# A change to a kernel

A Trainium2 kernel in Tile. Each change is traced through the code before it is run; then its result is given, and at the end why.

## The inputs

The reference program's inputs, by name, type and shape:

~~~text
x: float32 [4096, 256]
adj: float32 [4096, 4096]
L0_gnn_W: float32 [256, 256]
L0_gnn_b: float32 [256]
L0_gnn_a: float32 [8, 64]
L1_gnn_weight: float32 [256, 256]
L1_gnn_bias: float32 [256]
L2_gnn_W1: float32 [64, 256]
L2_gnn_W2: float32 [64, 64]
L2_gnn_W3: float32 [64, 256]
L2_gnn_U1: float32 [2, 256, 256]
L2_gnn_U2: float32 [2, 256, 256]
L2_gnn_ln_g: float32 [256]
L2_gnn_ln_b: float32 [256]
L3_gnn_W: float32 [512, 256]
L3_gnn_b: float32 [256]
~~~

## The kernel

This version passes the check below. Parts that the changes do not touch are left out, as marked.

~~~python
import math
from contextlib import ExitStack
import concourse.bass as bass
import concourse.tile as tile
from concourse import mybir
from concourse._compat import with_exitstack
from concourse.masks import make_identity
F32 = mybir.dt.float32
I32 = mybir.dt.int32
F32R = mybir.dt.float32r
BF16 = mybir.dt.bfloat16
FP8 = mybir.dt.float8e4
# ... lines 13 to 19 left out
DRAM = bass.MemoryType.DRAM
P = 128
# ... lines 22 to 36 left out
class Net:
    def __init__(self, ctx, tc, args, out):
        self.ctx, self.tc, self.nc, self.out = ctx, tc, tc.nc, out
        self.__dict__.update(args)
        self.N, self.D = self.x.shape
        self.NB = self.N // P
        assert self.D == 256 and self.N % 1024 == 0 and self.N <= 4096
# ... lines 44 to 106 left out
    def adj_space(self):
        N, NB = self.N, self.NB
        pool = self.ctx.enter_context(self.tc.tile_pool(name="adjs", bufs=1, space=DRAM))
        self.IT = min(1024, N)
        self.nad = pool.tile([N // self.IT, P, NB, self.IT], U8, name="nad")
        self.adjs = pool.tile([self.NB, P, self.NB, P], F32, name="adjs")
    def keep(self, pool, a, b, g, G=8):
# ... lines 114 to 122 left out
        for part in (slice(0, k), slice(k + 1, G)):
            if part.start < part.stop:
                nc.sync.dma_start(to[:, part, :], a[:, part, :].bitcast(F32))
    def adj_product(self, pool, ps, b, rhs, bufs=3, G=4):
        nc = self.nc
        for g in range(self.NB // G):
# ... lines 129 to 134 left out
            yield
    def bytes_of(self, pool, b, G=8):
        nas = []
        for g in range(self.NB // G):
            na = pool.tile([P, G, self.IT], U8, name="na", bufs=2 * (self.NB // G))
            self.nc.scalar.dma_start(na, self.nad[b * P // self.IT, :, g * G:(g + 1) * G, :])
            nas.append(na)
# ... lines 142 to 156 left out
    def layer0(self):
        nc, tc, NB, D, N = self.nc, self.tc, self.NB, self.D, self.N
        H, C = 8, 32
        C1 = C + 1
        IT = min(1024, N)
# ... lines 162 to 164 left out
        with ExitStack() as ctx:
            pool = ctx.enter_context(tc.tile_pool(name="l0", bufs=1))
            dram = ctx.enter_context(tc.tile_pool(name="l0d", bufs=1, space=DRAM))
# ... lines 168 to 171 left out
            lpd = dram.tile([H, N], F32, name="lpd")
            def row_logits(t, h, it):
                nc.gpsimd.dma_start(t, bass.AP(tensor=lpd.tensor, offset=lpd.offset + h * N + it * IT, ap=[[0, P], [1, IT]]))
# ... lines 175 to 179 left out
            zd = dram.tile([NB, P, H, C1], F32, name="zd")
            yd = dram.tile([NB, P, D // 2], F32, name="yd")
            gmd = dram.tile([2, P, NB, H // 2, 6 * C1], BF16, name="gmd")
            def early_mask(work, part):
                if part == 0:
                    nc.sync.dma_start(gm0, gmd[0, :, 0:8, 0])
                two = slice(2 * part, 2 * part + 2)
# ... lines 187 to 189 left out
                yield
# ... lines 191 to 195 left out
                yield
# ... lines 197 to 222 left out
            for half in range(2):
                for it in range(N // IT):
# ... lines 225 to 275 left out
                    if not half:
                        nc.gpsimd.dma_start(yd[i0:i0 + Q].rearrange("b p d -> p b d"), y)
                        continue
# ... lines 279 to 281 left out
                    for q in range(0, Q, 2):
# ... lines 283 to 285 left out
                        later.append(xs)
# ... lines 287 to 296 left out
    def factors0(self, wp, work, ps, both, nlc, fac):
# ... lines 298 to 302 left out
        for i, v in enumerate((lc, nlc, lp)):
# ... lines 304 to 334 left out
    def sums0(self, both, nlc, fac, lpd, nad, zd, gmd, then, early_mask):
        nc, tc, NB, D, N = self.nc, self.tc, self.NB, self.D, self.N
# ... lines 337 to 339 left out
        IT = min(1024, N)
        with ExitStack() as ctx:
# ... lines 342 to 369 left out
            for b in range(0, NB, 2):
                two = slice(b, b + 2)
# ... lines 372 to 426 left out
            def factored(b):
# ... lines 428 to 433 left out
                yield
                gb = work.tile([P, H, 3, 2 * C1], BF16, name="gb")
                nc.scalar.copy(gb[:, :, 0, :], v)
                yield
                nc.vector.tensor_sub(v, v, gb[:, :, 0, :])
                nc.scalar.copy(gb[:, :, 1, :], v)
                yield
# ... lines 441 to 444 left out
                yield
# ... lines 446 to 465 left out
            def closed(b, q, pz):
# ... lines 467 to 471 left out
                nc.vector.tensor_scalar(self.deg[:, b + q:b + q + 1], zt[:, 1, 0, C:C1], -1.0, float(N),
# ... lines 473 to 506 left out
    def general0(self, fac, zd, gmd, gm0):
# ... lines 508 to 513 left out
        with ExitStack() as ctx:
# ... lines 515 to 558 left out
            with tc.For_i(0, NB, Q) as i0:
                pens = []
                for g in range(NB // G):
# ... lines 562 to 567 left out
                    pens.append(t)
# ... lines 569 to 669 left out
    def attention_weights(self, psum):
# ... lines 671 to 676 left out
        yield
# ... lines 678 to 682 left out
    def layer1(self):
        nc, tc, NB, D, X = self.nc, self.tc, self.NB, self.D, self.X
        with self.ctx1 as ctx:
# ... lines 686 to 690 left out
            with tc.manual_schedule(engines={ET.PE, ET.Activation, ET.DVE, ET.Pool, ET.SP}):
                setup = self.attention_weights(psum)
                next(setup)
                for g in range(NB // 4):
# ... lines 695 to 711 left out
                    else:
                        ahead.append(self.adj_part(work, nas, 0, g - 4))
# ... lines 714 to 720 left out
            for b in range(NB):
                ps = psum.tile([P, 512], F32, name="ps_adj")
                now, ahead = ahead, None
                for g, a in enumerate(now):
                    self.keep(work, a, b, g)
                    for k in range(8):
                        jc = g * 8 + k
                        nc.tensor.matmul(ps, a[:, k, :], XD[:, jc].rearrange("p s d -> p (s d)"),
                                         start=(jc == 0), stop=(jc == NB - 1))
                if b + 1 < NB:
                    ahead = self.adj_pieces(work, nas, b + 1)
                xb = X[:, b:b + 1, :]
                nc.vector.tensor_add(xb[:, 0], xb[:, 0], ps[:, :D])
                nc.vector.tensor_add(xb[:, 0], xb[:, 0], ps[:, D:])
                nc.vector.tensor_add(xb[:, 0], xb[:, 0], row)
                self.layernorm(pool, xb, xb)
                nc.gpsimd.dma_start(self.xd[b, :, 0, :], xb[:, 0])
    def layer2(self):
        nc, tc, NB, D, X, N = self.nc, self.tc, self.NB, self.D, self.X, self.N
        A = 64
        HALF = N // 2
        with ExitStack() as ctx:
            self.ctx3 = ExitStack()
            rows2 = self.ctx3.enter_context(tc.tile_pool(name="l2", bufs=1))
            pool = ctx.enter_context(tc.tile_pool(name="l2s", bufs=1, side="right"))
            work = ctx.enter_context(tc.tile_pool(name="l2w", bufs=2, side="right"))
            psum = self.psum2 = self.ctx3.enter_context(tc.tile_pool(name="l2ps", bufs=2, space=PSUM))
            ps1 = self.ps2 = self.ctx3.enter_context(tc.tile_pool(name="l2ps1", bufs=1, space=PSUM))
            dram = ctx.enter_context(tc.tile_pool(name="l2d", bufs=1, space=DRAM))
            xo = self.xo
            wt = pool.tile([P, 2, 2, D], F32, name="wt")
            wkq = self.wkq
            es = [rows2.tile([P, 4096], F32, name=f"e{i}") for i in range(3)]
            affine = pool.tile([P, D], F32, name="affine")
            rdeg = pool.tile([P, NB], F32, name="rdeg")
            nc.vector.tensor_scalar_add(rdeg, self.deg, 1.0)
            nc.vector.reciprocal(rdeg, rdeg)
            start = pool.tile([P, 2], I32, name="start")
            nc.vector.memset(start[:, 0:1], LEAST_BITS)
            nc.vector.memset(start[:, 1:2], LEAST_BITS | 1 << (FREE_BITS - 1))
            ones = pool.tile([P, 1], F32, name="ones")
            nc.vector.memset(ones, 1.0)
            kT = rows2.tile([P, N], F32R, name="kT")
            consts = [math.log(math.sqrt(2 * math.pi) / N), *QUANTILE, -FEW, 0.5 * N, 14.0, 0.75, 0.5, 400.0, CENTRAL[1], -400.0]
            cs = pool.tile([P, len(consts)], F32, name="cs")
            for i, v in enumerate(consts):
                nc.vector.memset(cs[:, i:i + 1], v)
            spread = pool.tile([P, NB], F32, name="spread")
            hvar = pool.tile([P, NB], F32, name="hvar")
            rsp = pool.tile([P, NB], F32, name="rsp")
            qsp = pool.tile([P, NB], F32, name="qsp")
            lnr = pool.tile([P, NB], F32, name="lnr")
            Zs = pool.tile([P, NB], F32, name="Zs")
            above = pool.tile([P, NB], F32, name="above")
            cuts = pool.tile([P, NB], F32, name="cuts")
            hids = pool.tile([P, NB], F32, name="hids")
            ties = pool.tile([P, NB], F32, name="ties")
            M = N // 256
            T = N // 512
            tin = pool.tile([P, NB, T], BF16, name="tin")
            tto = pool.tile([P, NB, T], BF16, name="tto")
            qd = dram.tile([P, 2, N], F32, name="qd")
            xd = self.xd
            pd = dram.tile([NB, P, D], F32, name="pd")
# ... lines 785 to 790 stand in the diff
                return bass.ds(b, 1)
            def held(step, b, n):
                src = X if step else es[1].rearrange("p (b d) -> p b d", d=D)
                b = b if step else b % 16
                return src[:, b:b + n, :].rearrange("p q (c m) -> p q c m", c=2)
            def keys(step, src):
                ws, _, qs = es
                kr = ws[:, 0:NB * (A + 1)].rearrange("p (b m) -> p b m", m=A + 1)
                kept = work.tile([P, 2048], F32, name="v", bufs=1)
                mom = kept[:, :2 * A + 1]
                mom1 = kept[:A, 136:265]
                id2 = kept[:A, 272:400].rearrange("p (s m) -> p s m", s=2)
                sums = kept[A:A + 1, 400:528].rearrange("p (s m) -> p s m", s=2)
                qps = [t[A:, c:c + 1024].rearrange("p (s m) -> p s m", s=2) for t, c in ((kept, 1024), (ws, 3072))]
                for s in range(2):
                    nc.vector.tensor_copy(id2[:, s, :], self.ident[:A, :A])
                nc.vector.tensor_copy(mom1[:, :A], self.ident[:A, :A])
                nc.vector.memset(kr[:, :, A:A + 1], 1.0)
                for g in range(NB // 4):
                    yield
                    xT = held(step, 4 * g, 4)
                    pl = psum.tile([P, 2, 512], F32, name="ps_logit", bufs=2)
                    for c in range(2):
                        for q in range(4):
                            nc.tensor.transpose(pl[:, c, q * P:(q + 1) * P], src[:, 4 * g + q, c * P:(c + 1) * P], self.ident)
                    nc.scalar.copy(xT.rearrange("p q c m -> p c q m"), pl.rearrange("p c (q m) -> p c q m", q=4))
                    cols = slice(g * 512, (g + 1) * 512)
                    pk = psum.tile([P, 512], F32, name="ps_tp")
                    for c in range(2):
                        nc.tensor.matmul(pk, wkq[:, c].rearrange("p t m -> p (t m)"), xT[:, :, c, :],
                                         start=(c == 0), stop=(c == 1))
                    nc.vector.tensor_copy(qs[:A, cols], pk[:A, :])
                    nc.scalar.copy(qs[A:, cols], pk[A:, :])
                    qp = qps[g % 2]
                    nc.scalar.copy(qp[:, 0].bitcast(F32R), pk[A:, :])
                    nc.vector.tensor_sub(qp[:, 1].bitcast(F32R), qs[A:, cols], qp[:, 0])
                    pr = psum.tile([P, 512], F32, name="ps_tp")
                    for q in range(4):
                        nc.tensor.transpose(pr[:, q * A:(q + 1) * A], qs[:A, g * 512 + q * P:g * 512 + (q + 1) * P],
                                            self.ident[:A, :A])
                    nc.vector.tensor_copy(kr[:, 4 * g:4 * g + 4, :A],
                                          pr[:, :4 * A].rearrange("p (q m) -> p q m", q=4))
                    for t in range(2):
                        nc.sync.dma_start(qd[t * A:(t + 1) * A, :, cols], qp)
                for b in (16, 18):
                    project(step, b)
                pm = ps1.tile([P, 512], F32, name="ps_r")
                for b in range(NB):
                    nc.tensor.matmul(pm[:A + 1, :A + 1], kr[:, b, :], kr[:, b, :], start=(b == 0), stop=(b == NB - 1))
                nc.vector.tensor_scalar_mul(mom1[:, A:], pm[:A, :A + 1], 1.0 / N)
                nc.vector.tensor_copy(sums[:, 0], pm[A:A + 1, :A])
                nc.vector.tensor_scalar_mul(sums[:, 1], sums[:, 0], -1.0 / N / N)
                pc = psum.tile([P, 512], F32, name="ps_tp")
                nc.tensor.matmul(pc[:, :2 * A + 1], id2.rearrange("p s m -> p (s m)"), mom1, start=True, stop=True)
                nc.vector.tensor_copy(mom, pc[:, :2 * A + 1])
                minus = kept[:A, 130:131]
                nc.vector.tensor_scalar_mul(minus, mom[:A, 2 * A:], -1.0)
                for c in range(N // 1024):
                    cols = slice(c * 1024, (c + 1) * 1024)
                    nc.scalar.activation(kT[:A, cols], qs[:A, cols], AF.Identity, bias=minus)
                    nc.vector.scalar_tensor_tensor(kT[A:, cols], qs[:A, cols], mom[:A, 2 * A:], kT[:A, cols].bitcast(F32),
# ... lines 852 to 883 left out
            def product(q, out, sums):
                e2 = out.rearrange("p (c n) -> p c n", n=1024)
                for c in range(HALF // 512):
                    pl = psum.tile([P, 2, 512], F32, name="ps_logit", bufs=2)
                    for s in range(2):
                        for t in range(2):
                            nc.tensor.matmul(pl[:, s, :], q[:, t, :], kT[:, (2 * c + s) * 512:(2 * c + s + 1) * 512],
                                             start=(t == 0), stop=(t == 1))
                    nc.scalar.activation(e2[:, c], pl.rearrange("p s n -> p (s n)"), AF.Exp, accum_out=sums[:, c:c + 1])
                    yield
# ... lines 894 to 898 left out
            def evaluate(name, e, c, bufs=1):
                S = small(name, bufs=bufs)
                junk = work.tile([P, N], BF16, name="v", bufs=1)
# ... lines 902 to 907 left out
            def scores(b, q):
                zp = small("zp", HALF // 512, bufs=2)
                yield from product(q, es[b % 3][:, :N], zp)
                zj = small("zj", HALF // 512)
                nc.scalar.activation(zj, zp, AF.Identity, accum_out=Zs[:, b:b + 1])
            def guessed(step, b):
                above = ABOVE[step]
                e = es[b % 3][:, :N]
# ... lines 916 to 918 left out
                if step == 0:
                    nc.scalar.activation(t, Z, AF.Ln, scale=(1 - TOP_P) / N)
# ... lines 921 to 925 left out
                else:
                    nc.scalar.activation(t, Z, AF.Ln, scale=1 / N)
# ... lines 928 to 934 left out
                yield
# ... lines 936 to 958 left out
                if b < 2:
                    for k in range(4):
                        rest(k)
                    junk = work.tile([P, N], BF16, name="v", bufs=1)
                    nc.vector.scalar_tensor_tensor(junk, e, c1, e, op0=ALU.is_ge, op1=ALU.mult, accum_out=S1)
                else:
                    fs = small("fs", 4)
                    for s in range(2):
                        for i, f in ((0, AF.Relu), (2, AF.Sign)):
# ... lines 968 to 971 left out
                            yield
# ... lines 973 to 979 left out
                if step == 0:
                    yield c2, low, far, thr
# ... lines 982 to 987 left out
                yield c, lows, far, thr, pm, gw, sq
# ... lines 989 to 997 left out
            def nucleus(step, b, c, low, far, thr, pm=None, gw=None, sq=None, parts=()):
                e = es[b % 3][:, :N]
# ... lines 1000 to 1011 left out
                yield
                sb = small("sb", 2)
                cand = small("cand", M * 8, 1)
                for s in range(2):
# ... lines 1016 to 1018 left out
                                                   accum_out=sb[:, s:s + 1])
                    for k in range(M // 2):
                        j = s * (M // 2) + k
                        nc.vector.max(cand[:, 8 * j:8 * j + 8], v[:, k * 256:(k + 1) * 256])
                    yield
                c8 = cand.rearrange("p (j k) -> p j k", k=8)
                nc.vector.tensor_reduce(hids[:, b:b + 1], c8[:, :, 7], AX.X, ALU.max)
                top = small("top", TOPS, 1)
                rest = small("rest", M * 8, 1)
                left = cand
                for k in range(TOPS // 8):
                    nc.vector.max(top[:, 8 * k:8 * k + 8], left)
                    if k + 1 < TOPS // 8:
                        nc.vector.match_replace(rest, top[:, 8 * k:8 * k + 8], left, -1.0)
                        left = rest
                yield
                bef = small("bef", TOPS + 1, 1)
                nc.vector.tensor_scalar(bef[:, 0:1], Z, sb[:, 0:1], sb[:, 1:2], op0=ALU.subtract, op1=ALU.subtract)
                nc.gpsimd.tensor_copy(above[:, b:b + 1], bef[:, 0:1])
                nc.vector.tensor_tensor_scan(bef[:, 1:], ones.to_broadcast([P, TOPS]), top, bef[:, 0:1],
                                             op0=ALU.mult, op1=ALU.add)
                tmp = small("tmp", TOPS, 1)
                cut, K = cuts[:, b:b + 1], ties[:, b:b + 1]
                nc.vector.scalar_tensor_tensor(tmp, bef[:, :TOPS], thr, top, op0=ALU.is_ge, op1=ALU.mult)
                nc.vector.tensor_reduce(cut, tmp, AX.X, ALU.max)
                kept = small("kept", TOPS, 1)
                nc.vector.tensor_scalar(kept, bef[:, :TOPS], thr, None, op0=ALU.is_lt)
                nc.vector.scalar_tensor_tensor(tmp, top, cut, kept, op0=ALU.is_equal, op1=ALU.mult, accum_out=K)
                r = small("inv", bufs=3)
                least = small("least")
                nc.vector.scalar_tensor_tensor(tmp, top, 1.0, kept, op0=ALU.mult, op1=ALU.mult, accum_out=r)
                nc.gpsimd.tensor_scalar(least, Z, 1e-12, None, op0=ALU.mult)
                nc.gpsimd.tensor_scalar(r, r, bef[:, 0:1], least, op0=ALU.add, op1=ALU.max)
                nxt = small("nxt")
                nc.vector.tensor_scalar(tmp, top, cut, 1e30, op0=ALU.is_le, op1=ALU.mult)
                nc.vector.tensor_tensor(tmp, tmp, top, ALU.max)
                nc.vector.tensor_reduce(nxt, tmp, AX.X, ALU.min)
                nc.vector.tensor_tensor(nxt, nxt, hi, ALU.min)
                nc.vector.tensor_scalar(rest, cand, cut, None, op0=ALU.is_equal)
                with nc.allow_low_precision(reason="counts up to 16"):
                    nc.vector.tensor_reduce(tin[:, b, :], rest.rearrange("p (j k) -> p j k", k=16), AX.X, ALU.add)
                nc.vector.tensor_tensor_scan(tto[:, b, :], ones.to_broadcast([P, T]), tin[:, b, :], 0.0,
                                             op0=ALU.mult, op1=ALU.add)
                edge = small("edge", T)
                nc.vector.tensor_scalar(edge, tto[:, b, :], K, nxt, op0=ALU.is_gt, op1=ALU.mult)
                nc.vector.tensor_scalar(edge, edge, cut, None, op0=ALU.max)
                yield
                for j in range(T):
                    ec = e[:, j * 512:(j + 1) * 512]
                    nc.vector.scalar_tensor_tensor(ec, ec, edge[:, j:j + 1], ec, op0=ALU.is_ge, op1=ALU.mult)
                    if j in parts:
                        yield
                nc.vector.reciprocal(r, r)
                return r
            def reload(src, a, b):
                for k in range(a, b, 4):
                    to = min(k + 4, b)
                    nc.sync.dma_start(XD[:, k:to].bitcast(F32), src[k:to].rearrange("b p s d -> p b s d"))
# ... lines 1077 to 1082 stand in the diff
                            r2 = exact_nucleus(e2, Z)
                            if step == 1:
                                finish(b, whole(closing(b, attention(e2), r2, bases(b))))
                            else:
                                store(b, attention(e2), r2)
                    with tc.If(nc.values_load(row[:, NB - 1:NB], min_val=0, max_val=1) == 0):
                        e2, Z = exact_scores(NB - 1, e)
                        nc.vector.tensor_copy(r, exact_nucleus(e2, Z))
                    if step == 1:
                        reload(xtd, 0, NB - 4)
                        for ps, b, g, first in made:
                            if first:
                                nc.tensor.matmul(ps, kT[:, :P], XD[:, 0].rearrange("p s d -> p (s d)"),
                                                 start=False, stop=True)
                        for i, (ps, b, g, first) in enumerate(made):
                            a = kT[:, i % 8 * 512:i % 8 * 512 + 512].rearrange("p (k i) -> p k i", k=4)
                            times(ps, piece(step, b, g, a), g, first)
            def settled():
                ok = work.tile([P, NB], F32, name="okay", bufs=1)
                tmp = work.tile([P, NB], F32, name="okt", bufs=1)
                nc.vector.tensor_scalar(tmp, Zs, 1e30, None, op0=ALU.is_lt)
                nc.vector.scalar_tensor_tensor(ok, Zs, 1e-20, tmp, op0=ALU.is_gt, op1=ALU.mult)
                nc.vector.scalar_tensor_tensor(ok, cuts, 0.0, ok, op0=ALU.is_gt, op1=ALU.mult)
                nc.vector.tensor_tensor(tmp, hids, cuts, ALU.is_lt)
                nc.vector.tensor_mul(ok, ok, tmp)
                nc.vector.tensor_scalar_mul(tmp, Zs, TOP_P)
                nc.vector.tensor_tensor(tmp, above, tmp, ALU.is_lt)
                nc.vector.tensor_mul(ok, ok, tmp)
                nc.vector.tensor_sub(tto, tto, ties.unsqueeze(2).to_broadcast([P, NB, T]))
                nc.vector.tensor_sub(tin, tto, tin)
                flat = lambda t: t.rearrange("p b m -> p (b m)")
                nc.vector.tensor_scalar(flat(tto), flat(tto), 0.0, None, op0=ALU.is_gt)
                nc.vector.scalar_tensor_tensor(flat(tto), flat(tin), 0.0, flat(tto), op0=ALU.is_lt, op1=ALU.mult)
                nc.vector.tensor_reduce(tmp, tto, AX.X, ALU.max)
                nc.vector.scalar_tensor_tensor(ok, tmp, 0.0, ok, op0=ALU.is_equal, op1=ALU.mult)
                yield
                pt = psum.tile([P, 512], F32, name="ps_tp")
                nc.tensor.transpose(pt[:NB, :P], ok, self.ident)
                each = work.tile([NB, 1], F32, name="each", bufs=1)
                nc.vector.tensor_reduce(each, pt[:NB, :P], AX.X, ALU.min)
                yield
                pt = psum.tile([P, 512], F32, name="ps_tp")
                nc.tensor.transpose(pt[:1, :NB], each, self.ident[:NB, :NB])
                row = work.tile([1, NB + 1], I32, name="row", bufs=1)
                nc.vector.tensor_copy(row[:, :NB], pt[:1, :NB])
                nc.vector.tensor_reduce(row[:, NB:], pt[:1, :NB], AX.X, ALU.min)
                nc.scalar.dma_start(rowd, row)
                return rowd
            def exact_scores(b, e):
                q = work.tile([P, 2, P], F32R, name="q", bufs=2)
                nc.sync.dma_start(q.bitcast(F32), qd[:, :, bass.ds(b * P, P)])
                for c in range(N // 512):
                    pl = bank()
                    for t in range(2):
                        nc.tensor.matmul(pl, q[:, t, :], kT[:, c * 512:(c + 1) * 512], start=(t == 0), stop=(t == 1))
                    nc.scalar.copy(e[:, c * 512:(c + 1) * 512], pl)
                nb = work.tile([P, 1], F32, name="nb", bufs=1)
                nc.vector.tensor_reduce(nb, e, AX.X, ALU.max)
# ... lines 1141 to 1144 left out
            def exact_nucleus(e, Z):
# ... lines 1146 to 1148 left out
                junk = work.tile([P, N], BF16, name="v", bufs=1)
# ... lines 1150 to 1170 left out
                sums = work.tile([P, N // CH], F32, name="sums", bufs=1)
                before = -1.0
                for c in range(N // CH):
# ... lines 1174 to 1208 left out
            def diffusion(step, b):
                pr = ps1.tile([P, 512], F32, name="ps_r")
                yield from self.adj_product(work, pr, b, lambda jc: XD[:, jc])
# ... lines 1212 to 1223 left out
            def diffused(step, b, pr, xb):
                dif = work.tile([P, 2, D], F32, name="dif", bufs=1)
                if step == 1:
                    nc.scalar.mul(dif.rearrange("p s d -> p (s d)"), pr, rdeg[:, at(b)])
                    yield
# ... lines 1229 to 1232 left out
                yield
                nc.vector.scalar_tensor_tensor(dif[:, 0], pr[:, :D], rdeg[:, at(b)], dif[:, 1], op0=ALU.mult, op1=ALU.add)
                nc.gpsimd.tensor_add(xb[:, 0], xb[:, 0], dif[:, 0])
            def keep(step, b, xb):
                if step == 1:
                    yield
# ... lines 1239 to 1242 left out
                yield
                nc.vector.tensor_sub(part[:, 1], xb[:, 0], part[:, 0].bitcast(F32))
                yield
# ... lines 1246 to 1255 left out
            def whole(steps):
                while True:
# ... lines 1258 to 1274 left out
            def project(step, b):
                two = slice(b, b + 2)
# ... lines 1277 to 1287 left out
                else:
                    xT = held(step, b, 2)
# ... lines 1290 to 1292 left out
                                         start=(c == 0), stop=(c == 1))
                nth = (b - 16) % NB // 2
                ring = [es[2][:, i + nth % 4 * 512:i + nth % 4 * 512 + 512].rearrange("p (q d) -> p q d", d=D)
                        for i in (0, 2048)] if step and 2 <= nth <= 12 else ()
                xb = ring[0] if ring else work.tile([P, 2, D], F32, name="xb", bufs=2)
                if step == 0:
                    nc.scalar.copy(XD[:, two, 0, :], pl[:, :, :D])
                    nc.scalar.copy(xb, pl[:, :, D:])
                    nc.vector.tensor_sub(XD[:, two, 1, :], pl[:, :, :D], XD[:, two, 0, :].bitcast(F32))
                    nc.scalar.dma_start(rows(pd[two]), xb)
                    xs = work.tile([P, 2, D], F32, name="part", bufs=1)
                    nc.gpsimd.tensor_add(xs, X[:, two, :], affine.unsqueeze(1).to_broadcast([P, 2, D]))
                    nc.gpsimd.dma_start(rows(xd[two, :, 1, :]), xs)
                else:
                    nc.sync.dma_start(xb, rows(xd[two, :, 0, :]))
                    nc.scalar.copy(X[:, two, :], pl[:, :, :D])
                    xs = ring[1] if ring else work.tile([P, 2, D], F32, name=("part", "dif")[b // 2 % 2], bufs=1)
                    nc.scalar.copy(xs, pl[:, :, D:])
                    nc.gpsimd.tensor_add(xb, xb, xs)
                    nc.gpsimd.dma_start(rows(xd[two, :, 0, :]), xb)
            def store(b, pa, r):
                h = work.tile([P, 1, D], F32, name="h", bufs=3)
                nc.scalar.mul(h[:, 0], pa[:, :D], r)
                nc.scalar.dma_start(xad[at(b)].rearrange("o p d -> (o p) d"), h[:, 0])
            def closing(b, pa, r, xb, queue=nc.scalar):
                h = work.tile([P, 1, D], F32, name="h", bufs=3)
                hb = h[:, 0]
                nc.scalar.mul(hb, pa[:, :D], r)
                nc.gpsimd.tensor_add(hb, hb, xb[:, 0])
                yield
                self.layernorm(work, h, h, nc.gpsimd)
                nc.gpsimd.tensor_mul(hb, hb, affine)
                nc.gpsimd.tensor_add(hb, hb, xb[:, 1])
                yield
                self.layernorm(work, h, h, nc.gpsimd)
                yield
                queue.dma_start(xo[at(b), :, 0].rearrange("o p d -> (o p) d"), hb)
                return h
            def ahead3(b, h, pz, last=False, queue=nc.scalar):
                part = XD[:, b] if last else work.tile([P, 2, D], F32, name="part", bufs=1).bitcast(F32R)
                nc.scalar.copy(part[:, 0], pz[:, D:])
                nc.scalar.copy(h[:, 0], pz[:, :D])
                nc.vector.tensor_sub(part[:, 1], pz[:, D:], part[:, 0].bitcast(F32))
                yield
                if not last:
                    queue.dma_start(xtd[at(b)].rearrange("o p s d -> (o p) s d"), part.bitcast(F32))
                queue.dma_start(xo[at(b), :, 1].rearrange("o p d -> (o p) d"), h[:, 0])
            def finish(b, h, last=False):
                whole(ahead3(b, h, weighted(turned(h[:, 0], bank()), bank()), last))
            def weights(step):
                ut, queue = ((self.u1t, nc.sync), (self.u2t, nc.gpsimd))[step]
                for i in range(2):
                    queue.dma_start(wt[:, :, i], ut[1 - i].rearrange("(c p) m -> p c m", p=P))
                queue.dma_start(affine, row_broadcast((self.ln_b, self.ln_g)[step], D))
            def piece(step, b, g, a=None):
                if a is None:
                    a = work.tile([P, 4, P], F32R, name="adj_piece", bufs=3)
                nc.sync.dma_start(a.bitcast(F32), self.adjs[b, :, 4 * g:4 * g + 4, :])
# ... lines 1351 to 1356 stand in the diff
                    nc.tensor.matmul(ps, a[:, k, :], XD[:, jc].rearrange("p s d -> p (s d)"),
                                     start=(first and k == 0), stop=(jc == NB - 1))
            def partly(ps, b, g):
                a = piece(0, b, g)
                for k in range(4):
# ... lines 1362 to 1373 stand in the diff
                    yield
            weights(0)
            for step in range(2):
                nc.scalar.preload_act_table_set("natural_log_exp_and_others")
                if step == 0:
                    found = keys(0, X)
                found = whole(found)
                whole(scores(0, queries(0)))
                spreads(step, *found)
                guess = drained(guessed(step, 0))
                rs, edge = {}, nucleus(step, 0, *guess)
                if step == 1:
                    whole(scores(1, queries(1)))
                    guess = drained(guessed(step, 1))
                if step == 0:
                    firsts = [ps1.tile([P, 512], F32, name=name) for name in ("ps_a", "ps_r")]
                for b in range(0, NB, 2):
                    if b == 16 and step == 0:
                        whole(scores(1, queries(1)))
                        guess = drained(guessed(step, 1))
                    if edge:
                        v = result(edge)
                        if v is not None:
                            rs[0], edge = v, None
                    if b > 2:
                        project(step, (b + 16) % NB)
                    if b >= 16 and step == 0:
                        for row in range(2):
                            partly(firsts[row], row, (b // 2 - 4) % 8)
                if step == 0:
                    weights(1)
                else:
                    for k in range(2):
                        nc.gpsimd.dma_start(wt[:, :, k], self.w3[k * D:(k + 1) * D].rearrange("(c p) m -> p c m", p=P))
                if step == 0:
                    xb = base(step, 0)
                    whole(diffused(step, 0, firsts[0], xb))
                    whole(keep(step, 0, xb))
                    pr = firsts[1]
                aTs = [turn(es[0], g) for g in range(2)]
                q = queries(2)
                if step == 0:
                    xb = base(step, 1)
                xc, pa, done, guessing = None, None, {}, iter(())
                usual = (0, 0, 2, 1, 2, 1, 2, 0) if step == 0 else (0, 0, 2, 1, 1, 2, 1, 1)
                dd = 2 + step
                rows_of = (xfd, xtd)[step]
                banks, made = {}, []
                if step == 0:
                    freed = {(-1, 4): (0, 4), (-1, 5): (4, 7), (-1, 6): (7, 10), (-1, 7): (10, 14), (0, 0): (14, 18),
                             (0, 1): (18, 21), (0, 2): (21, 23), (0, 3): (23, 25), (0, 4): (25, 27), (0, 5): (27, 28)}
                else:
                    freed = {(-1, 5): (4, 7), (-1, 6): (7, 10), (-1, 7): (10, 13), (0, 0): (13, 16), (0, 1): (16, 18),
                             (0, 2): (18, 20), (0, 3): (20, 22), (0, 4): (22, 24), (0, 5): (0, 2), (0, 6): (2, 4),
                             (1, 1): (24, 26), (1, 2): (26, 28)}
                if step == 0:
                    todo = [(k, g) for g in range(7) for k in range(3)]
                else:
                    todo = [(k, g) for g in (1, 2, 3, 4, 5, 0, 6) for k in range(2)]
                    todo += [(2, g) for g in (1, 0, 2, 3, 4, 5, 6)]
                    todo += [(3, 0), (4, 1), (3, 1), (4, 0), (3, 2), (4, 2), (3, 3), (4, 3), (3, 4), (4, 4),
                             (3, 5), (4, 5), (3, 6), (4, 6)]
                five = {ET.PE, ET.Activation, ET.DVE, ET.Pool, ET.SP}
                with tc.manual_schedule(engines=five):
                    for b in range(NB - 1):
# ... lines 1439 to 1452 left out
                        for s in range(8):
                            if s == 0:
                                if b:
                                    if step == 0:
                                        store(b - 1, pa, rs.pop(b - 1))
                                    else:
                                        close = closing(b - 1, pa, rs.pop(b - 1), xc, queue=nc.gpsimd)
                                        next(close)
                                if b + dd - 1 < NB and (b or step == 0):
                                    difs = diffused(step, b + dd - 1, pr, xb)
                                    next(difs)
                                    kept = keep(step, b + dd - 1, xb)
                                pa = ps1.tile([P, 512], F32, name="ps_a")
                                guessing = guessed(step, b + 2) if ahead else iter(())
                            if s < 2 and ahead:
                                next(score)
                                next(score)
                                if s == 1:
                                    next(score, None)
                            if step == 1 and b - 2 in done:
                                if s == 2:
                                    pl = psum.tile([P, 2, 512], F32, name="ps_logit", bufs=2)
                                    xT = turned(done[b - 2][:, 0], pl[:, 0])
                                elif s == 3:
                                    pz = weighted(xT, pl[:, 1])
                            if b + dd == NB and s == 2 - (step == 0):
                                pairs = psum.tile([P, 2, 512], F32, name="ps_logit", bufs=2)
                                third = ps1.tile([P, 512], F32, name="ps_r")
                                banks.update({0: pairs[:, 0], 1: pairs[:, 1], 2: third})
                            for _ in range(pieces[s]):
                                next(beside)
                            if (b + dd - NB, s) in freed:
                                reload(rows_of, *freed[b + dd - NB, s])
                            gather(pa, aTs.pop(0), s)
                            if s == 3 and step == 1 and b - 2 in done:
                                put = ahead3(b - 2, done.pop(b - 2), pz, queue=nc.gpsimd)
                                next(put)
                            if s in (1, 3, 7) and close:
                                v = result(close)
                                if s == 7:
                                    done[b - 1] = v
                            if s in (2, 4, 6) and kept:
                                result(kept)
                            if s == 6 and put:
                                whole(put)
                            if s == 2 and ahead and b + 3 < NB:
                                q = queries(b + 3)
                            if s == 6:
                                if b + dd < NB:
                                    xb = base(step, b + dd)
                                if step == 1:
                                    xc = bases(b, nc.gpsimd)
                            if 2 <= s < 7 and ahead:
                                if s == 2:
                                    next(guessing)
                                guess = next(guessing)
                            elif s == 7:
                                whole(guessing)
                            if s < 6:
# ... lines 1512 to 1517 stand in the diff
                                row = settled()
                                next(row)
                            if s < 6:
                                aTs.append(turn(es[b % 3], s + 2))
                            elif ahead:
                                aTs.append(turn(es[(b + 1) % 3], s - 6))
                            if s > 5 and not ahead:
                                if s == 6:
                                    next(row)
                                    next(edge)
                                else:
                                    row = result(row)
                                    rs[b + 1] = whole(edge)
                        if b + dd < NB:
                            pr = result(beside)
                        if b + dd == NB - 1:
                            beside = early(step, todo, banks, made)
                            next(beside)
                    b = NB - 1
                    if step == 1:
                        banks.update({3: pl[:, 0], 4: pl[:, 1]})
                    r = rs.pop(b)
                    if step == 0:
                        store(b - 1, pa, rs.pop(b - 1))
                        whole(beside)
                    else:
                        close = closing(b - 1, pa, rs.pop(b - 1), xc)
                        next(close)
                        for _ in range(6):
                            next(beside)
                flag = nc.values_load(row[:, NB:], min_val=0, max_val=1)
# ... lines 1549 to 1557 stand in the diff
                        whole(keep(1, k, sums[k]))
                    pa = ps1.tile([P, 512], F32, name="ps_a")
                    aTs = [turn(es[b % 3], 0)]
                    found = keys(1, X)
                    next(found)
                    for g in range(8):
                        if g < 7:
                            aTs.append(turn(es[b % 3], g + 1))
                        gather(pa, aTs.pop(0), g)
                        to = min(4 * g + 4, NB - 1)
                        nc.sync.dma_start(X[:, 4 * g:to, :], xad[4 * g:to].rearrange("b p d -> p b d"))
                        if g > 1:
                            next(found)
                    nc.scalar.mul(X[:, b, :], pa[:, :D], r)
                    continue
                with tc.manual_schedule(engines=five):
                    nas = [t[:, i * 2048:(i + 1) * 2048].bitcast(U8).rearrange("p (k i) -> p k i", k=8)
                           for t in (es[2], es[0]) for i in range(2)]
                    self.load_bytes(nas, 0, 0)
                    xb = bases(b)
                    h = done.pop(b - 2)
                    xT = turned(h[:, 0], bank())
                    pa = ps1.tile([P, 512], F32, name="ps_a")
                    aTs = [turn(es[b % 3], 0)]
                    for g in range(8):
                        if g < 7:
                            aTs.append(turn(es[b % 3], g + 1))
                        if g in (0, 6):
                            put = ahead3(b - 2 + g // 6, h, weighted(xT, bank()))
                        if g in (3, 5, 7):
                            next(beside)
                        gather(pa, aTs.pop(0), g)
                        if g in (2, 4):
                            k = NB - 5 + g // 2
                            reload(xtd, k, k + 1)
                        if g == 3:
                            lasts = []
                            for k in range(2):
                                two = work.tile([P, 2, P], F32R, name="q", bufs=2)
                                nc.sync.dma_start(two.bitcast(F32),
                                                  self.adjs[2 * k:2 * k + 2, :, NB - 1, :].rearrange("b p i -> p b i"))
                                lasts += [two[:, 0], two[:, 1]]
                        if g in (0, 3):
                            next(close)
                        if g in (1, 7):
                            whole(put)
                        if g == 5:
                            h = whole(close)
                            xT = turned(h[:, 0], bank())
                    close = closing(b, pa, r, xb)
                    ps = ps1.tile([P, 512], F32, name="ps_a")
                    a = [kT[:, i * 1024:(i + 1) * 1024].rearrange("p (k i) -> p k i", k=8) for i in range(4)]
                    def product(i):
                        for jc in range(8 * i, 8 * i + 8 - (i == 3)):
                            nc.tensor.matmul(ps, a[i][:, jc % 8, :], XD[:, jc].rearrange("p s d -> p (s d)"),
                                             start=(jc == 0), stop=False)
                    next(close)
                    next(close)
                    self.cast3(nas, 5, a, nc.scalar)
# ... lines 1617 to 1624 left out
                    for k in range(5):
                        t = piece(1, k, 7)
                        times(banks[k], t, 7, ks=range(3))
                    lasts.append(t[:, 3])
# ... lines 1629 to 1638 left out
                    for t, to in zip(lasts + [a[3][:, 7]], [banks[k] for k in range(5)] + [ps]):
# ... lines 1640 to 1643 left out
                self.early3 = [banks[k] for k in range(5)] + [ps]
# ... lines 1645 to 1648 left out
    def cast3(self, nas, b, pieces, engine=None):
        nc = self.nc
        at = b * P % self.IT
        for g, (a, na) in enumerate(zip(pieces, nas)):
# ... lines 1653 to 1756 left out
~~~

## The check

Each version is built for the chip and then run in the instruction-level simulator with its race detector on. The run must end, and the outputs must be finite and agree with the reference within bounds. A version can fail by a data race, a semaphore race, a deadlock, NaN or inf, wrong values, a read of memory that it has not written, or a refusal by the build. The simulator fills memory that was never written with NaN and refuses most reads of bytes that still belong to an earlier tile. Tile gives a tile its slot at its first write; tiles of one tag take their slots in the order in which the code first writes them, while other ready work may be reordered; a deadlock over slots is found when the kernel is built. The race detector takes semaphore waits and drains, with what follows from them, as order. Queue order serves between TensorE's matmuls and transposes, except in the row-tile case below; on another engine it does not order a compute instruction's write after an earlier compute instruction's read, whatever the distance. It also counts as data races, when nothing orders them, two engines on one PSUM bank and 32-partition quadrant, reads included; two matmuls from different row tiles of one tiling mode into one bank and quadrant; and two Pool instructions in which different Q7 cores both read or both write the same 16 partitions, the cores being counted from each operand's start partition. A wait on an engine's compute instruction covers its earlier compute instructions. Most reads of SBUF or PSUM bytes last written under another tensor's name are refused, padding included.

## Change 1, to the kernel above

~~~diff
--- before.py
+++ after.py
@@ -785,6 +785,7 @@
             xad = dram.tile([NB, P, D], F32, name="xad")
             xfd = dram.tile([NB, P, 2, D], F32, name="xfd")
             xtd = dram.tile([NB, P, 2, D], F32, name="xtd")
+            kd = dram.tile([N // 512, P, 512], F32, name="kd")
             rowd = dram.tile([1, NB + 1], I32, name="rowd")
             XD = self.XD
             def at(b):
@@ -1077,6 +1078,8 @@
             def mend(step, row, flag, e, r, made=()):
                 spare = es[(NB - 2) % 3][:, :N]
                 with tc.If(flag == 0):
+                    for i in range(N // 512):
+                        nc.sync.dma_start(kT[:, i * 512:(i + 1) * 512].bitcast(F32), kd[i])
                     with tc.For_i(0, NB - 1, 1) as b:
                         with tc.If(nc.values_load(row[:, at(b)], min_val=0, max_val=1) == 0):
                             e2, Z = exact_scores(b, spare)
@@ -1351,6 +1354,9 @@
                 if step == 1 and b // 4 == g:
                     nc.gpsimd.tensor_sub(a[:, b % 4, :], a[:, b % 4, :].bitcast(F32), self.ident)
                 return a
+            def key_slot(i):
+                i = i % 8 * 512
+                return kT[:, i:i + 512].rearrange("p (k i) -> p k i", k=4)
             def times(ps, a, g, first=False, ks=range(4)):
                 for k in ks:
                     jc = 4 * g + k
@@ -1362,12 +1368,17 @@
                     nc.tensor.matmul(ps, a[:, k, :], XD[:, 4 * g + k].rearrange("p s d -> p (s d)"),
                                      start=(g == 4 and k == 0), stop=(g == 3 and k == 3))
             def early(step, todo, banks, made):
-                held = [piece(step, *t) for t in todo[:2]]
-                yield
+                held, issued, until = [], 0, 26 if step else len(todo)
                 started = set()
-                for i, (b, g) in enumerate(todo):
-                    if i + 2 < len(todo):
-                        held.append(piece(step, *todo[i + 2]))
+                for i in range(-1, len(todo)):
+                    while issued < len(todo) and issued <= i + (6 if 2 * step <= issued < until else 2):
+                        in_keys = 2 * step <= issued < until
+                        held.append(piece(step, *todo[issued], key_slot(issued) if in_keys else None))
+                        issued += 1
+                    if i < 0:
+                        yield
+                        continue
+                    b, g = todo[i]
                     times(banks[b], held.pop(0), g, b not in started)
                     made.append((banks[b], b, g, b not in started))
                     started.add(b)
@@ -1512,6 +1523,9 @@
                                 v = result(edge)
                                 if v is not None:
                                     rs[b + 1] = v
+                            if s == 5 and 2 <= b < 2 + N // 512:
+                                cols = slice((b - 2) * 512, (b - 1) * 512)
+                                nc.sync.dma_start(kd[b - 2], kT[:, cols].bitcast(F32))
                             if s == 0 and difs:
                                 whole(difs)
                             if s == 4 and not ahead:
@@ -1549,9 +1563,10 @@
                 mend(step, row, flag, es[b % 3][:, :N], r, made[:] if step else ())
                 if step == 0:
                     reload(rows_of, NB - 4, NB)
+                    ends = [piece(0, k, 7, key_slot(5 + k)) for k in range(3)]
                     sums = [base(1, 0), base(1, 1)]
                     for k in range(3):
-                        times(banks[k], piece(0, k, 7), 7)
+                        times(banks[k], ends[k], 7)
                         if k == 2:
                             sums.append(base(1, 2))
                         whole(diffused(1, k, banks[k], sums[k]))
~~~

### Trace

1. The hunks in order.
 - Hunk 1: new DRAM tile `kd`, [N // 512, P, 512] F32, i.e. 8 x 128 x 512 for N = 4096.
 - Hunk 2: `mend`, inside `tc.If(flag == 0)`, reloads `kT` from `kd` in eight sync DMAs.
 - Hunk 3: `key_slot(i)` gives a [P, 4, P] view of `kT` at column `i % 8 * 512`.
 - Hunk 4: `early` issues its pieces further ahead, some into `kT` instead of tag `adj_piece` (bufs=3).
 - Hunk 5: at s == 5 of trips b = 2..9, one 512-column slice of `kT` is saved to `kd[b - 2]`.
 - Hunk 6: after `mend(0)`, the three pieces with g = 7 go to key slots 5, 6, 7.

2. `kd` shape and dtype. `kd[i]` is [128, 512] F32 and the source `kT[:, cols].bitcast(F32)` is [128, 512] F32, so no cast is asked of a sync DMA, which the Trainium skill's DMA page ties to GpSimd. SBUF does not grow; DRAM grows by 2 MiB. `kT` is F32R and already gets its bits by compute writes; `adj_piece` tiles are likewise F32R filled through `bitcast(F32)`. Legal.

3. Is all of `kd` written before `mend` reads it? b = 2 saves columns 0..511, b = 5 saves 1536..2047, b = 9 saves 3584..4095. Eight slices cover 4096, under the name `kd`, in both steps. The save at b = 9 precedes `early` by about twenty trips, so `kd` holds real keys. The writes of step 1 follow the possible reads of step 0 through tracked dependencies. Closed.

4. When does `kT` stop being read? `product` reads `kT[:, (2 * c + s) * 512:...]` for c = 0..3, thus all 4096 columns per row block. In the loop, `guessing = guessed(step, b + 2) if ahead` reads `es[(b + 2) % 3]`, and `if s < 2 and ahead: next(score)` runs four chunks at s = 0 and 1. `q = queries(b + 3)` at s == 2 serves the next trip. Scores 0 and 1 come before the loop, `queries(2)` just before it, so trip b scores row block b + 2. The setting of `ahead` is left out. The printed uses fix its last trip: `if s == 4 and not ahead` starts `settled` and `rs[b + 1] = whole(edge)` closes block 31, both fitting b = 30 only. Thus the last scores, block 31, run at b = 29, s = 0 and 1.

5. When does `early` start? `if b + dd == NB - 1` with NB = 32. Step 0 has dd = 2, so after trip 29. Step 1 has dd = 3, so after trip 28. In both cases `next(beside)` follows at once.

6. `early` in step 0, first `next`: i = -1, `until` = len(todo) = 21, `2 * step` = 0. For issued = 0 the bound is -1 + 6 = 5, so pieces 0..5 go to key slots 0..5 after trip 29. Block 31's scores were taken earlier in that trip. The tracked read-then-write dependency makes the DMAs wait. At i = 0 piece 6 goes to slot 6, at i = 1 piece 7 to slot 7, at i = 2 piece 8 to slot 0, whose reader was item 0. At i = 14 piece 20 goes to slot 4, the last. `held.pop(0)` takes them in order. Step 0 holds.

7. `early` in step 1, first `next`, after trip 28: `until` = 26, `2 * step` = 2.
 - issued = 0: outside 2..25, bound -1 + 2 = 1, issued with `None`, into `adj_piece`.
 - issued = 1: bound 1, issued into `adj_piece`.
 - issued = 2: `2 <= 2 < 26` holds, bound is -1 + 6 = 5, issued into `key_slot(2)`, columns 1024..1535.
 - issued = 3, 4, 5: same bound, columns 1536..3071.
 - issued = 6: 6 <= 5 fails.
 Only then does `if i < 0: yield` return. So four adjacency pieces enter `kT` columns 1024..3071 before trip 29.

8. Does anything keep these writes behind block 31's scores? Inside `manual_schedule` with all five engines the code order stands. The tracked dependencies put the DMAs after the reads of block 30's scores and put the later matmuls after the DMAs. Trip 29, s = 0, c = 1 multiplies `q[:, t, :]` by `kT[:, 1024:1536]` and `kT[:, 1536:2048]`, and c = 2 (s = 1) by 2048..3071. Those bytes are now adjacency values of pieces 2..5, under the same tensor name `kT`. No race and no unwritten read follows, since everything is ordered and written; the values are wrong for half of the columns.

9. Could `times` or the trip's piece count delay this? In trip 29 no item is consumed at s = 0 or 1, `banks` being made only at s == 2, but issuing already happened in the first `next`. The guard `2 * step` keeps only pieces 0 and 1 out of `kT`; it does not hold pieces 2..5 until trip 29 has scored.

10. Could `mend` hide it? `settled` tests Zs, cuts, hids, above and ties, all computed from the corrupted `e` of block 31. It does not compare `e` with keys. A flagged row would reload true keys and recompute block 31, which would repair the result. This depends on the data: the estimate from key moments could miss the corrupted distribution. Nothing printed makes that certain. An exponential over 1e30 would also be flagged. This is the main doubt.

11. Slots in step 1 after that. todo has 14 + 7 + 14 = 35 items. Pieces 26..34 use `adj_piece` with bound i + 2: at most i, i + 1, i + 2 are live, three slots. Key pieces span i..i + 6, seven of eight slots. `piece` with b // 4 == g subtracts `ident` with GpSimd, all SBUF, full 128 partitions. Items of `beside` remain after `mend`; the calls are partly left out, yet the last items stand in `adj_piece`, not in reloaded `kT`. No deadlock shows.

12. Hunk 6: `key_slot(5 + k)` for k = 0..2 gives slots 5, 6, 7. `mend(0)` is complete and `keys(1, X)` rewrites `kT` only later, with tracked order. `a` is not None in `piece`, and `times(banks[k], ends[k], 7)` reads the same views. Closed.

13. Weighing. The save, reload, step 0 and `ends` hold. In step 1 pieces 2..5 overwrite columns 1024..3071 of the keys one trip before the last scores. Block 31 of step 1 then attends by logits that are products with adjacency entries, finite but unrelated to the keys, and this happens on every schedule. The forecast is wrong values in the last 128 rows of layer 2's second step and in what layer 3 makes of them, with a repair by `mend` as the way it might escape.

Verdict before the run: it gives wrong values (chance of passing: 10 in 100).

### Result

The version produced NaN or inf.

~~~text
NonfiniteError: dt.float32@z_44573_set:[[1, 128], [1, 1]]_acted has 128 nonfinite elements, 100%
~~~

## Trying a fix

Step 7 found it: the first `next` puts pieces 2..5 into `kT` columns 1024..3071 before trip 29 scores block 31. The 128 nonfinite elements of `z_44573_set` are one value per partition, likely from the left-out arithmetic of `guessed`. Those key slots must wait until that scoring ends.

~~~diff
--- before.py
+++ after.py
@@ -1372,5 +1372,5 @@
                 started = set()
                 for i in range(-1, len(todo)):
-                    while issued < len(todo) and issued <= i + (6 if 2 * step <= issued < until else 2):
+                    while issued < len(todo) and issued <= i + (6 if i >= step - 1 and 2 * step <= issued < until else 2):
                         in_keys = 2 * step <= issued < until
                         held.append(piece(step, *todo[issued], key_slot(issued) if in_keys else None))
~~~

In step 1 the first `next` now issues only pieces 0 and 1, both into `adj_piece`. The next one needs `banks`, which are made at s == 2 of trip 29, after all four score chunks. At i = 0 pieces 2..6 follow, and at most seven of eight slots are live. Step 0 is unchanged. The doubt is that `z` is not printed, so a second fault in `mend` or later could be what the message names. Chance of passing: 86 in 100.

The patched version passed the check.

The pass confirms that the early writes to key slots caused the failure; how `z` became nonfinite stays a guess at left-out lines, and the patched version was not run on a chip. The patch cures the fault. It gives up only the head start of pieces 2 to 5 before trip 29; from i = 0 the deeper prefetch stands. The run does not show whether it took the `mend` branch with the `kd` reload, so that hunk is not proven alone.

## Why change 1 failed

Tile's tracked dependencies hold a write behind the reads that precede it in code order; a read that comes later in the code gets the new bytes. That rule comes from the language and the code. Before the change `early` filled only `adj_piece` tiles, so `kT` kept its keys through the loop.

A chip would compute the same corrupt scores. `settled` requires `Zs` below 1e30, and `mend` reloads `kd` and recomputes a flagged block, so an all-inf block could be mended there (not run). Whether the output would be harmed is unclear.

The trace in hindsight. Steps 7 and 8 found the real cause with the right pieces, columns and trip. The error is in step 13's reading of the outcome, "finite but unrelated to the keys": finiteness was assumed. `nc.scalar.activation(e2[:, c], pl.rearrange("p s n -> p (s n)"), AF.Exp, accum_out=sums[:, c:c + 1])` carries no shift, whereas `exact_scores` takes a row maximum, `nc.vector.tensor_reduce(nb, e, AX.X, ALU.max)`. So the fast path stays finite only while the logits are small enough for `AF.Exp`, and adjacency columns remove the ground for expecting that.

Step 10 came near, noting that a value over 1e30 would be flagged. It weighed this only as a way to escape, although the check also fails by NaN or inf, and a nonfinite intermediate can fail the run before `mend` is reached.

The printed code shows that overflow was open. It does not print the input magnitudes that would make it certain, and the pass of the patched version does not tell overflow from another way to a nonfinite value. The counts in steps 6 and 7 hold, and so do step 11's counts of items and slots.

To carry over. When a change reuses an operand buffer before its last reader, work out the first prefetch for each step value. If the corrupted product feeds an `Exp` without a maximum subtracted, weigh overflow on the way before forecasting finite wrong values, even where a later fallback could mend the result.
